# A change to a kernel

A Trainium2 kernel in Tile for eight cores. Each change is traced through the code before it is run; then its result is given, and at the end why.

## The inputs

From the reference program:

~~~python
kernel_name = 'mk_adj_resnorm_d2_adj_r2_710379'
~~~

The reference program's inputs, by name, type and shape, before any split over the cores:

~~~text
x: bfloat16 [4096, 128]
adj: bfloat16 [4096, 4096]
L0_gnn_x2: bfloat16 [4096, 128]
L0_gnn_eps1: bfloat16 [1]
L0_gnn_eps2: bfloat16 [1]
L0_gnn_W1: bfloat16 [3, 128, 128]
L0_gnn_b1: bfloat16 [3, 128]
L0_gnn_W2: bfloat16 [3, 128, 128]
L0_gnn_b2: bfloat16 [3, 128]
L0_gnn_Wm: bfloat16 [128, 256]
L0_gnn_bm: bfloat16 [128]
L1_gnn_W: bfloat16 [128, 128]
L1_gnn_b: bfloat16 [128]
~~~

## The kernel

This version passes the check below.

~~~python
import concourse.bass as bass
import concourse.tile as tile
from concourse import mybir
from concourse.masks import make_identity
BF = mybir.dt.bfloat16
F32 = mybir.dt.float32
ALU = mybir.AluOpType
ACT = mybir.ActivationFunctionType
NB = 4
GROUPS = [list(range(8))]
def input_shard_spec():
    return {}
def kernel(tc, ins, outs):
    nc = tc.nc
    adj, x, x2 = ins["adj"], ins["x"], ins["L0_gnn_x2"]
    out = outs[0]
    pid = nc.partition_id()
    adj_v = adj.rearrange("(a c r m e) (q k) -> r c e q m a k", a=4, c=2, r=8, m=32, e=2, q=4)
    x_v = [t.rearrange("(q c r m e) d -> q c m r (e d)", q=4, c=2, r=8, m=32, e=2) for t in (x, x2)]
    xo_v = x.rearrange("(q c r m e) d -> q r m c (e d)", q=4, c=2, r=8, m=32, e=2)
    out_v = out.rearrange("(q c r m e) d -> q c m r (e d)", q=4, c=2, r=8, m=32, e=2)
    with (
        tc.sbuf_pool(name="const", bufs=1) as cp,
        tc.sbuf_pool(name="nat", bufs=1) as npool,
        tc.sbuf_pool(name="work", bufs=3) as wp,
        tc.psum_pool(name="pacc", bufs=4) as pacc,
        tc.psum_pool(name="pmlp", bufs=2) as pmlp,
        tc.psum_pool(name="ptu", bufs=2) as ptu,
    ):
        adjT = cp.tile([128, 8, 2, NB, 128], F32, name="adjT")
        adjTb = adjT[:].bitcast(BF).rearrange("p r c b (i e) -> p r c b i e", e=2)
        xx = cp.tile([128, 2, 8, 2, 320], BF, name="xx")
        zall = [cp.tile([128, 8, 128], BF, name=f"zall{b}") for b in range(NB)]
        yall = [cp.tile([128, 8, 256], BF, name=f"yall{b}") for b in range(2)]
        w1n = cp.tile([96, 4, 128], BF, name="w1n")
        w2n = cp.tile([96, 4, 128], BF, name="w2n")
        wmn = cp.tile([128, 256], BF, name="wmn")
        wln = cp.tile([128, 128], BF, name="wln")
        brow = cp.tile([6, 128], BF, name="brow")
        bmrow = cp.tile([1, 256], BF, name="bmrow")
        blrow = cp.tile([1, 128], BF, name="blrow")
        epsb = cp.tile([128, 2], BF, name="epsb")
        xo = cp.tile([128, 4, 128], BF, name="xo")
        ident = cp.tile([128, 128], BF, name="ident")
        ones = cp.tile([128, 128], BF, name="ones")
        make_identity(nc, ident[:])
        nc.vector.memset(ones[:], 1.0)
        nc.vector.memset(xx[:, :, :, :, 31:32], 1.0)
        nc.vector.memset(xx[:, :, :, :, 288:289], 1.0)
        epsln = cp.tile([128, 1], F32, name="epsln")
        nc.vector.memset(epsln[:], 1e-5)
        def load_x(engs, h):
            for t in range(2):
                for q in range(4):
                    engs[(t * 4 + q) % len(engs)].dma_start(
                        xx[32 * q:32 * q + 32, t, :, h, 32:288], x_v[t][q, h])
        nats = {}
        def load_adj(engs, b, h0, h1):
            nat = npool.tile([128, 4, 512 * (h1 - h0)], BF, name=f"nat{b}_{h0}")
            for q in range(4):
                engs[q % len(engs)].dma_start(
                    nat[32 * q:32 * q + 32],
                    adj_v[bass.ds(pid, 1), b // 2, b % 2, q, :, :, 512 * h0:512 * h1].rearrange("o m a c -> (o m) a c"))
            nats[b, h0] = (nat, h1)
        def transpose_adj(b, h0):
            nat, h1 = nats[b, h0]
            src = nat[:].bitcast(F32).rearrange("p a (c k) -> p a c k", k=256)
            for h in range(h0, h1):
                for a in range(4):
                    nc.vector.transpose(adjT[:, :, h, b, 32 * a:32 * a + 32],
                                        src[:, a, h - h0, :].rearrange("p (r m) -> p r m", m=32))
        S, A, P = nc.sync, nc.scalar, nc.gpsimd
        load_adj([S, A], 0, 0, 1)
        load_x([S, A], 0)
        load_adj([S, A], 1, 0, 1)
        P.dma_start(w1n[:], ins["L0_gnn_W1"].rearrange("l o i -> (l o i)").rearrange("(p s i) -> p s i", p=96, s=4))
        P.dma_start(w2n[:], ins["L0_gnn_W2"].rearrange("l o i -> (l o i)").rearrange("(p s i) -> p s i", p=96, s=4))
        P.dma_start(wmn[:], ins["L0_gnn_Wm"][:, :])
        P.dma_start(wln[:], ins["L1_gnn_W"][:, :])
        P.dma_start(brow[0:3, :], ins["L0_gnn_b1"][:, :])
        P.dma_start(brow[3:6, :], ins["L0_gnn_b2"][:, :])
        P.dma_start(bmrow[:, 0:128], ins["L0_gnn_bm"][:].unsqueeze(0))
        P.dma_start(blrow[:], ins["L1_gnn_b"][:].unsqueeze(0))
        P.dma_start(epsb[:, 0:1], ins["L0_gnn_eps1"][:].unsqueeze(0).to_broadcast([128, 1]))
        P.dma_start(epsb[:, 1:2], ins["L0_gnn_eps2"][:].unsqueeze(0).to_broadcast([128, 1]))
        for q in range(4):
            P.dma_start(xo[32 * q:32 * q + 32].rearrange("m (c e) d -> m c (e d)", c=2),
                        xo_v[q, bass.ds(pid, 1)].rearrange("o m c k -> (o m) c k"))
        load_adj([S, A], 2, 0, 1)
        load_x([S, A], 1)
        load_adj([S, A], 0, 1, 2)
        load_adj([S, A], 1, 1, 2)
        load_adj([S, A], 2, 1, 2)
        load_adj([S, A], 3, 0, 2)
        with tc.collective(replica_groups=GROUPS, shared_outs=[t[:] for t in zall + yall], sems=6) as cc:
            w1T = cp.tile([128, 384], BF, name="w1T")
            w2T = cp.tile([128, 384], BF, name="w2T")
            wcat = cp.tile([128, 2, 256], BF, name="wcat")
            rx = cp.tile([128, 256], BF, name="rx")
            xoT = cp.tile([128, 4, 128], BF, name="xoT")
            bT = cp.tile([128, 6], F32, name="bT")
            bmT = cp.tile([128, 1], BF, name="bmT")
            wsum = cp.tile([128, 128], F32, name="wsum")
            blb = cp.tile([128, 128], F32, name="blb")
            for wn, wT in ((w1n, w1T), (w2n, w2T)):
                pw = pmlp.tile([128, 4, 96], BF, name="pw", tag="mlp")
                for s in range(4):
                    nc.tensor.transpose(pw[:, s, :], wn[:, s, :], ident[0:96, 0:96])
                nc.vector.tensor_copy(wT[:].rearrange("i (p s) -> i s p", s=4), pw[:])
            pw = pmlp.tile([128, 3, 128], BF, name="pw2", tag="mlp")
            nc.tensor.transpose(pw[:, 0, :], wmn[:, 0:128], ident[:])
            nc.tensor.transpose(pw[:, 1, :], wmn[:, 128:256], ident[:])
            nc.tensor.transpose(pw[:, 2, :], wln[:], ident[:])
            nc.vector.tensor_copy(wcat[:, :, 0:128], pw[:, 0:2, :])
            nc.vector.tensor_copy(rx[:, 128:256], pw[:, 2, :])
            nc.gpsimd.tensor_copy(rx[:, 0:128], ident[:])
            pw = pmlp.tile([128, 8], BF, name="pb", tag="mlp")
            nc.tensor.transpose(pw[:, 0:6], brow[:], ident[0:6, 0:6])
            nc.tensor.transpose(pw[:, 6:7], bmrow[:, 0:128], ident[0:1, 0:1])
            nc.vector.tensor_copy(bT[:], pw[:, 0:6])
            nc.vector.tensor_copy(bmT[:], pw[:, 6:7])
            pw = pmlp.tile([128, 4, 128], F32, name="pww", tag="mlp")
            nc.tensor.matmul(pw[:, 0, :], wmn[:, 0:128], rx[:, 128:256], start=True, stop=True)
            nc.tensor.matmul(pw[:, 1, :], wmn[:, 128:256], rx[:, 128:256], start=True, stop=True)
            nc.tensor.matmul(pw[:, 2, :], ones[:], rx[:, 128:256], start=True, stop=True)
            nc.tensor.matmul(pw[:, 3, :], ones[0:1, :], blrow[:], start=True, stop=True)
            nc.vector.tensor_copy(wcat[:, :, 128:256], pw[:, 0:2, :])
            nc.vector.tensor_copy(wsum[:], pw[:, 2, :])
            nc.vector.tensor_copy(blb[:], pw[:, 3, :])
            pw = pmlp.tile([1, 128], F32, name="pbm", tag="mlp")
            nc.tensor.matmul(pw[:], bmT[:], rx[:, 128:256], start=True, stop=True)
            nc.vector.tensor_copy(bmrow[:, 128:256], pw[:])
            eps2 = cp.tile([128, 2], F32, name="eps2")
            nc.vector.tensor_scalar_add(eps2[:], epsb[:], 2.0)
            pw = pmlp.tile([128, 4, 128], BF, name="pxo", tag="mlp")
            for b in range(4):
                nc.tensor.transpose(pw[:, b, :], xo[:, b, :], ident[:])
            nc.vector.tensor_copy(xoT[:], pw[:])
            z = cp.tile([128, NB, 128], BF, name="z")
            x1b = cp.tile([128, NB, 128], F32, name="x1b")
            y = cp.tile([128, NB, 128], BF, name="y")
            dcol = cp.tile([128, NB], F32, name="dcol")
            ndcol = cp.tile([128, NB], F32, name="ndcol")
            accs = {}
            def l0(b, h):
                if b not in accs:
                    accs[b] = pacc.tile([128, 2, 130], F32, name="acc", tag="acc")
                acc = accs[b]
                for r in range(8):
                    for e in range(2):
                        nc.tensor.matmul(acc[:, :, e:e + 129], adjTb[:, r, h, b, :, e],
                                         xx[:, :, r, h, 31 + 129 * e:160 + 129 * e],
                                         start=(h == 0 and r == 0 and e == 0), stop=(h == 1 and r == 7 and e == 1),
                                         skip_group_check=True)
            def mlp(b):
                acc = accs[b]
                h = wp.tile([128, 2, 128], BF, name="h")
                nc.scalar.activation(h[:, 0, :], acc[:, 0, 1:129], ACT.Copy, scale=eps2[:, 0:1])
                nc.vector.tensor_scalar_mul(h[:, 1, :], acc[:, 1, 1:129], eps2[:, 1:2])
                deg = wp.tile([128, 5], F32, name="deg")
                nc.vector.tensor_copy(deg[:, 4:5], acc[:, 1, 0:1])
                nc.vector.scalar_tensor_tensor(deg[:, 0:1], acc[:, 1, 129:130], 1.0, deg[:, 4:5], ALU.add, ALU.add)
                nc.vector.tensor_scalar(deg[:, 1:2], deg[:, 0:1], 1e-30, None, ALU.max)
                nc.scalar.activation(deg[:, 2:3], deg[:, 1:2], ACT.Sqrt)
                nc.vector.reciprocal(deg[:, 3:4], deg[:, 2:3])
                nc.vector.scalar_tensor_tensor(dcol[:, b:b + 1], deg[:, 0:1], 0.0, deg[:, 3:4], ALU.is_gt, ALU.mult)
                nc.vector.tensor_scalar_mul(ndcol[:, b:b + 1], dcol[:, b:b + 1], -1.0)
                tu = ptu.tile([128, 256], F32, name="tu", tag="tu")
                nc.tensor.matmul(tu[:], xoT[:, b, :], rx[:], start=True, stop=False)
                nc.tensor.matmul(tu[:], ones[0:1, :], bmrow[:], start=False, stop=False)
                pt = pmlp.tile([128, 2, 128], BF, name="pt", tag="mlp")
                nc.tensor.transpose(pt[:, 0, :], h[:, 0, :], ident[:])
                nc.tensor.transpose(pt[:, 1, :], h[:, 1, :], ident[:])
                hT = wp.tile([128, 2, 128], BF, name="hT")
                nc.vector.tensor_copy(hT[:], pt[:])
                for l in range(3):
                    pm = pmlp.tile([128, 2, 128], F32, name="pm", tag="mlp")
                    nc.tensor.matmul(pm[:, 0, :], w1T[:, l * 128:(l + 1) * 128], hT[:, 0, :], start=True, stop=True)
                    nc.tensor.matmul(pm[:, 1, :], w2T[:, l * 128:(l + 1) * 128], hT[:, 1, :], start=True, stop=True)
                    hT = wp.tile([128, 2, 128], BF, name="hT")
                    nc.scalar.activation(hT[:, 0, :], pm[:, 0, :], ACT.Relu, bias=bT[:, l:l + 1])
                    nc.vector.tensor_scalar(hT[:, 1, :], pm[:, 1, :], bT[:, 3 + l:4 + l], 0.0, ALU.add, ALU.max)
                nc.tensor.matmul(tu[:], hT[:, 0, :], wcat[:, 0, :], start=False, stop=False)
                nc.tensor.matmul(tu[:], hT[:, 1, :], wcat[:, 1, :], start=False, stop=True)
                st = wp.tile([128, 6], F32, name="st")
                nc.vector.bn_stats(st[:], tu[:, 0:128])
                mv = wp.tile([128, 2], F32, name="mv")
                nc.vector.bn_aggr(mv[:], st[:])
                sr = wp.tile([128, 3], F32, name="sr")
                nc.scalar.activation(sr[:, 0:1], mv[:, 1:2], ACT.Sqrt, bias=epsln[:])
                u = wp.tile([128, 128], F32, name="u")
                nc.vector.scalar_tensor_tensor(u[:], wsum[:], mv[:, 0:1], tu[:, 128:256], ALU.mult, ALU.subtract)
                nc.vector.reciprocal(sr[:, 1:2], sr[:, 0:1])
                nc.vector.tensor_scalar(z[:, b, :], u[:], sr[:, 1:2], ndcol[:, b:b + 1], ALU.mult, ALU.mult)
                x1 = wp.tile([128, 128], F32, name="x1")
                nc.vector.tensor_scalar(x1[:], tu[:, 0:128], mv[:, 0:1], sr[:, 1:2], ALU.subtract, ALU.mult)
                nc.gpsimd.tensor_add(x1b[:, b, :], x1[:], blb[:])
                inc = cc.remote_dma_broadcast_einops(zall[b][:], z[:, b, :], remote_sem=cc.sems[b], repeat="R p f -> S p R f")
                cc.wait_inc(cc.sems[b], inc, acquire=[zall[b][:]])
            pouts = {}
            def l1(b, q):
                if q not in pouts:
                    pouts[q] = pacc.tile([128, 128], F32, name="pout", tag="acc")
                    nc.tensor.matmul(pouts[q][:], ident[:], z[:, q, :], start=True, stop=False, skip_group_check=True)
                for r in range(8):
                    nc.tensor.matmul(pouts[q][:], adjTb[:, r, b // 2, q, :, b % 2], zall[b][:, r, :],
                                     start=False, stop=(b == NB - 1 and r == 7), skip_group_check=True)
            def final(q):
                t = wp.tile([128, 128], F32, name="t")
                nc.vector.scalar_tensor_tensor(t[:], pouts[q][:], dcol[:, q:q + 1], x1b[:, q, :], ALU.mult, ALU.add)
                st = wp.tile([128, 6], F32, name="st")
                nc.vector.bn_stats(st[:], t[:])
                mv = wp.tile([128, 2], F32, name="mv")
                nc.vector.bn_aggr(mv[:], st[:])
                sr = wp.tile([128, 3], F32, name="sr")
                nc.scalar.activation(sr[:, 0:1], mv[:, 1:2], ACT.Sqrt, bias=epsln[:])
                nc.vector.reciprocal(sr[:, 1:2], sr[:, 0:1])
                nc.vector.tensor_scalar(y[:, q, :], t[:], mv[:, 0:1], sr[:, 1:2], ALU.subtract, ALU.mult)
                if q % 2:
                    c = q // 2
                    inc = cc.remote_dma_broadcast_einops(yall[c][:], y[:, q - 1:q + 1, :].rearrange("p e d -> p (e d)"),
                                                         remote_sem=cc.sems[4 + c], repeat="R p f -> S p R f")
                    cc.wait_inc(cc.sems[4 + c], inc, acquire=[yall[c][:]])
                    for k in range(4):
                        [nc.sync, nc.scalar][k % 2].dma_start(out_v[k, c], yall[c][32 * k:32 * k + 32])
            transpose_adj(0, 0)
            l0(0, 0)
            transpose_adj(1, 0)
            l0(1, 0)
            transpose_adj(2, 0)
            l0(2, 0)
            transpose_adj(0, 1)
            l0(0, 1)
            transpose_adj(1, 1)
            mlp(0)
            l0(1, 1)
            transpose_adj(2, 1)
            mlp(1)
            l0(2, 1)
            transpose_adj(3, 0)
            mlp(2)
            l0(3, 0)
            l0(3, 1)
            mlp(3)
            for b in range(NB):
                for q in range(NB):
                    l1(b, q)
            for q in range(NB):
                final(q)
~~~

## The check

Each version is built for the chip and then run in the instruction-level simulator with its race detector on. The run must end, and the outputs must be finite and agree with the reference within bounds. A version can fail by a data race, a semaphore race, a deadlock, NaN or inf, wrong values, a read of memory that it has not written, or a refusal by the build. The simulator fills memory that was never written with NaN and refuses most reads of bytes that still belong to an earlier tile. Tile gives a tile its slot at its first write; tiles of one tag take their slots in the order in which the code first writes them, while other ready work may be reordered; a deadlock over slots is found when the kernel is built.

## Change 1, to the kernel above

~~~diff
--- before.py
+++ after.py
@@ -11,25 +11,27 @@
 def input_shard_spec():
     return {}
 def kernel(tc, ins, outs):
+    with tc.manual_schedule():
+        kernel_body(tc, ins, outs)
+def kernel_body(tc, ins, outs):
     nc = tc.nc
     adj, x, x2 = ins["adj"], ins["x"], ins["L0_gnn_x2"]
     out = outs[0]
-    pid = nc.partition_id()
-    adj_v = adj.rearrange("(a c r m e) (q k) -> r c e q m a k", a=4, c=2, r=8, m=32, e=2, q=4)
-    x_v = [t.rearrange("(q c r m e) d -> q c m r (e d)", q=4, c=2, r=8, m=32, e=2) for t in (x, x2)]
-    xo_v = x.rearrange("(q c r m e) d -> q r m c (e d)", q=4, c=2, r=8, m=32, e=2)
-    out_v = out.rearrange("(q c r m e) d -> q c m r (e d)", q=4, c=2, r=8, m=32, e=2)
+    S, A, P = nc.sync, nc.scalar, nc.gpsimd
+    adj_v = adj.rearrange("(o a m r e) (c q k) -> r o e c q m a k", o=2, a=4, m=32, r=8, e=2, c=2, q=4)
+    x_v = [t.rearrange("(c p j e) d -> c p j (e d)", c=2, p=128, j=8, e=2) for t in (x, x2)]
+    xo_v = x.rearrange("(c p r e) d -> r p c (e d)", c=2, p=128, r=8, e=2)
+    out_v = out.rearrange("(c p r e) d -> c p r (e d)", c=2, p=128, r=8, e=2)
     with (
         tc.sbuf_pool(name="const", bufs=1) as cp,
-        tc.sbuf_pool(name="nat", bufs=1) as npool,
         tc.sbuf_pool(name="work", bufs=3) as wp,
         tc.psum_pool(name="pacc", bufs=4) as pacc,
         tc.psum_pool(name="pmlp", bufs=2) as pmlp,
-        tc.psum_pool(name="ptu", bufs=2) as ptu,
+        tc.psum_pool(name="ptu", bufs=1) as ptu,
     ):
         adjT = cp.tile([128, 8, 2, NB, 128], F32, name="adjT")
         adjTb = adjT[:].bitcast(BF).rearrange("p r c b (i e) -> p r c b i e", e=2)
-        xx = cp.tile([128, 2, 8, 2, 320], BF, name="xx")
+        xx = cp.tile([128, 2, 2, 8, 320], BF, name="xx")
         zall = [cp.tile([128, 8, 128], BF, name=f"zall{b}") for b in range(NB)]
         yall = [cp.tile([128, 8, 256], BF, name=f"yall{b}") for b in range(2)]
         w1n = cp.tile([96, 4, 128], BF, name="w1n")
@@ -41,170 +43,201 @@
         blrow = cp.tile([1, 128], BF, name="blrow")
         epsb = cp.tile([128, 2], BF, name="epsb")
         xo = cp.tile([128, 4, 128], BF, name="xo")
+        wtmp = cp.tile([128, 1], F32, name="wtmp")
         ident = cp.tile([128, 128], BF, name="ident")
         ones = cp.tile([128, 128], BF, name="ones")
-        make_identity(nc, ident[:])
+        half = cp.tile([128, 1], F32, name="half")
+        epsln = cp.tile([128, 1], F32, name="epsln")
+        zero = cp.tile([128, 1], F32, name="zero")
+        nat = [[cp.tile([128, 4, 512], BF, name=f"nat{b}_{c}") for c in range(2)] for b in range(NB)]
+        tus = [ptu.tile([128, 2, 256], F32, name=f"tu{k}") for k in range(2)]
+        def load_x(eng, t, c, g):
+            eng.dma_start(xx[:, t, c, 4 * g:4 * g + 4, 32:288], x_v[t][c, :, 4 * g:4 * g + 4, :])
+        def load_adj(eng, pid, b, c, qs):
+            for q in qs:
+                eng.dma_start(
+                    nat[b][c][32 * q:32 * q + 32],
+                    adj_v[bass.ds(pid, 1), b // 2, b % 2, c, q].rearrange("o m a k -> (o m) a k"))
         nc.vector.memset(ones[:], 1.0)
         nc.vector.memset(xx[:, :, :, :, 31:32], 1.0)
         nc.vector.memset(xx[:, :, :, :, 288:289], 1.0)
-        epsln = cp.tile([128, 1], F32, name="epsln")
+        nc.vector.memset(half[:], 0.5)
         nc.vector.memset(epsln[:], 1e-5)
-        def load_x(engs, h):
-            for t in range(2):
-                for q in range(4):
-                    engs[(t * 4 + q) % len(engs)].dma_start(
-                        xx[32 * q:32 * q + 32, t, :, h, 32:288], x_v[t][q, h])
-        nats = {}
-        def load_adj(engs, b, h0, h1):
-            nat = npool.tile([128, 4, 512 * (h1 - h0)], BF, name=f"nat{b}_{h0}")
-            for q in range(4):
-                engs[q % len(engs)].dma_start(
-                    nat[32 * q:32 * q + 32],
-                    adj_v[bass.ds(pid, 1), b // 2, b % 2, q, :, :, 512 * h0:512 * h1].rearrange("o m a c -> (o m) a c"))
-            nats[b, h0] = (nat, h1)
-        def transpose_adj(b, h0):
-            nat, h1 = nats[b, h0]
-            src = nat[:].bitcast(F32).rearrange("p a (c k) -> p a c k", k=256)
-            for h in range(h0, h1):
-                for a in range(4):
-                    nc.vector.transpose(adjT[:, :, h, b, 32 * a:32 * a + 32],
-                                        src[:, a, h - h0, :].rearrange("p (r m) -> p r m", m=32))
-        S, A, P = nc.sync, nc.scalar, nc.gpsimd
-        load_adj([S, A], 0, 0, 1)
-        load_x([S, A], 0)
-        load_adj([S, A], 1, 0, 1)
+        nc.vector.memset(zero[:], 0.0)
+        load_x(S, 0, 0, 0)
+        pida = A.partition_id()
+        load_x(S, 1, 0, 0)
+        pids = S.partition_id()
+        pidp = P.partition_id()
+        load_adj(A, pida, 0, 0, (0, 1, 2, 3))
+        A.activation(wtmp[:], half[:], ACT.Sqrt)
+        load_x(S, 0, 0, 1)
+        load_x(S, 1, 0, 1)
+        load_adj(S, pids, 1, 0, (0, 1))
+        load_adj(P, pidp, 1, 0, (2, 3))
+        make_identity(nc, ident[:])
+        load_adj(S, pids, 2, 0, (0, 1))
+        load_adj(P, pidp, 2, 0, (2, 3))
+        load_adj(S, pids, 3, 0, (0, 1))
         P.dma_start(w1n[:], ins["L0_gnn_W1"].rearrange("l o i -> (l o i)").rearrange("(p s i) -> p s i", p=96, s=4))
         P.dma_start(w2n[:], ins["L0_gnn_W2"].rearrange("l o i -> (l o i)").rearrange("(p s i) -> p s i", p=96, s=4))
+        load_adj(P, pidp, 3, 0, (2, 3))
         P.dma_start(wmn[:], ins["L0_gnn_Wm"][:, :])
         P.dma_start(wln[:], ins["L1_gnn_W"][:, :])
         P.dma_start(brow[0:3, :], ins["L0_gnn_b1"][:, :])
         P.dma_start(brow[3:6, :], ins["L0_gnn_b2"][:, :])
+        P.dma_start(epsb[:, 0:1], ins["L0_gnn_eps1"][:].unsqueeze(0).to_broadcast([128, 1]))
+        P.dma_start(epsb[:, 1:2], ins["L0_gnn_eps2"][:].unsqueeze(0).to_broadcast([128, 1]))
         P.dma_start(bmrow[:, 0:128], ins["L0_gnn_bm"][:].unsqueeze(0))
         P.dma_start(blrow[:], ins["L1_gnn_b"][:].unsqueeze(0))
-        P.dma_start(epsb[:, 0:1], ins["L0_gnn_eps1"][:].unsqueeze(0).to_broadcast([128, 1]))
-        P.dma_start(epsb[:, 1:2], ins["L0_gnn_eps2"][:].unsqueeze(0).to_broadcast([128, 1]))
-        for q in range(4):
-            P.dma_start(xo[32 * q:32 * q + 32].rearrange("m (c e) d -> m c (e d)", c=2),
-                        xo_v[q, bass.ds(pid, 1)].rearrange("o m c k -> (o m) c k"))
-        load_adj([S, A], 2, 0, 1)
-        load_x([S, A], 1)
-        load_adj([S, A], 0, 1, 2)
-        load_adj([S, A], 1, 1, 2)
-        load_adj([S, A], 2, 1, 2)
-        load_adj([S, A], 3, 0, 2)
+        P.dma_start(xo[:].rearrange("p (c e) d -> p c (e d)", c=2),
+                    xo_v[bass.ds(pidp, 1)].rearrange("o p c k -> (o p) c k"))
+        load_x(S, 0, 1, 0)
+        load_x(S, 1, 1, 0)
+        load_adj(S, pids, 0, 1, (0, 1))
+        load_adj(P, pidp, 0, 1, (2, 3))
+        load_x(S, 0, 1, 1)
+        load_x(S, 1, 1, 1)
+        for b in range(1, NB):
+            load_adj(S, pids, b, 1, (0, 1))
+            load_adj(P, pidp, b, 1, (2, 3))
         with tc.collective(replica_groups=GROUPS, shared_outs=[t[:] for t in zall + yall], sems=6) as cc:
             w1T = cp.tile([128, 384], BF, name="w1T")
             w2T = cp.tile([128, 384], BF, name="w2T")
             wcat = cp.tile([128, 2, 256], BF, name="wcat")
             rx = cp.tile([128, 256], BF, name="rx")
+            wlc = cp.tile([128, 128], BF, name="wlc")
+            wmean = cp.tile([128, 2], F32, name="wmean")
             xoT = cp.tile([128, 4, 128], BF, name="xoT")
             bT = cp.tile([128, 6], F32, name="bT")
             bmT = cp.tile([128, 1], BF, name="bmT")
-            wsum = cp.tile([128, 128], F32, name="wsum")
             blb = cp.tile([128, 128], F32, name="blb")
-            for wn, wT in ((w1n, w1T), (w2n, w2T)):
-                pw = pmlp.tile([128, 4, 96], BF, name="pw", tag="mlp")
-                for s in range(4):
-                    nc.tensor.transpose(pw[:, s, :], wn[:, s, :], ident[0:96, 0:96])
-                nc.vector.tensor_copy(wT[:].rearrange("i (p s) -> i s p", s=4), pw[:])
-            pw = pmlp.tile([128, 3, 128], BF, name="pw2", tag="mlp")
-            nc.tensor.transpose(pw[:, 0, :], wmn[:, 0:128], ident[:])
-            nc.tensor.transpose(pw[:, 1, :], wmn[:, 128:256], ident[:])
-            nc.tensor.transpose(pw[:, 2, :], wln[:], ident[:])
-            nc.vector.tensor_copy(wcat[:, :, 0:128], pw[:, 0:2, :])
-            nc.vector.tensor_copy(rx[:, 128:256], pw[:, 2, :])
-            nc.gpsimd.tensor_copy(rx[:, 0:128], ident[:])
-            pw = pmlp.tile([128, 8], BF, name="pb", tag="mlp")
-            nc.tensor.transpose(pw[:, 0:6], brow[:], ident[0:6, 0:6])
-            nc.tensor.transpose(pw[:, 6:7], bmrow[:, 0:128], ident[0:1, 0:1])
-            nc.vector.tensor_copy(bT[:], pw[:, 0:6])
-            nc.vector.tensor_copy(bmT[:], pw[:, 6:7])
-            pw = pmlp.tile([128, 4, 128], F32, name="pww", tag="mlp")
-            nc.tensor.matmul(pw[:, 0, :], wmn[:, 0:128], rx[:, 128:256], start=True, stop=True)
-            nc.tensor.matmul(pw[:, 1, :], wmn[:, 128:256], rx[:, 128:256], start=True, stop=True)
-            nc.tensor.matmul(pw[:, 2, :], ones[:], rx[:, 128:256], start=True, stop=True)
-            nc.tensor.matmul(pw[:, 3, :], ones[0:1, :], blrow[:], start=True, stop=True)
-            nc.vector.tensor_copy(wcat[:, :, 128:256], pw[:, 0:2, :])
-            nc.vector.tensor_copy(wsum[:], pw[:, 2, :])
-            nc.vector.tensor_copy(blb[:], pw[:, 3, :])
-            pw = pmlp.tile([1, 128], F32, name="pbm", tag="mlp")
-            nc.tensor.matmul(pw[:], bmT[:], rx[:, 128:256], start=True, stop=True)
-            nc.vector.tensor_copy(bmrow[:, 128:256], pw[:])
             eps2 = cp.tile([128, 2], F32, name="eps2")
-            nc.vector.tensor_scalar_add(eps2[:], epsb[:], 2.0)
-            pw = pmlp.tile([128, 4, 128], BF, name="pxo", tag="mlp")
-            for b in range(4):
-                nc.tensor.transpose(pw[:, b, :], xo[:, b, :], ident[:])
-            nc.vector.tensor_copy(xoT[:], pw[:])
             z = cp.tile([128, NB, 128], BF, name="z")
             x1b = cp.tile([128, NB, 128], F32, name="x1b")
             y = cp.tile([128, NB, 128], BF, name="y")
             dcol = cp.tile([128, NB], F32, name="dcol")
-            ndcol = cp.tile([128, NB], F32, name="ndcol")
             accs = {}
-            def l0(b, h):
+            def warmup(n):
+                pd = pmlp.tile([128, 128], F32, name="pd", tag="mlp")
+                for _ in range(n):
+                    nc.tensor.matmul(pd[:], ones[:], ones[:], start=True, stop=True)
+            def transpose_adj(b, c):
+                src = nat[b][c][:].bitcast(F32).rearrange("p a (m j) -> p a j m", j=8)
+                dst = adjT[:, :, c, b, :].rearrange("p j (a m) -> p a j m", a=4)
+                for g in range(2):
+                    for a in range(4):
+                        nc.vector.transpose(dst[:, a, 4 * g:4 * g + 4], src[:, a, 4 * g:4 * g + 4])
+            def l0(b, c, js):
                 if b not in accs:
                     accs[b] = pacc.tile([128, 2, 130], F32, name="acc", tag="acc")
                 acc = accs[b]
-                for r in range(8):
+                for j in js:
                     for e in range(2):
-                        nc.tensor.matmul(acc[:, :, e:e + 129], adjTb[:, r, h, b, :, e],
-                                         xx[:, :, r, h, 31 + 129 * e:160 + 129 * e],
-                                         start=(h == 0 and r == 0 and e == 0), stop=(h == 1 and r == 7 and e == 1),
+                        nc.tensor.matmul(acc[:, :, e:e + 129], adjTb[:, j, c, b, :, e],
+                                         xx[:, :, c, j, 31 + 129 * e:160 + 129 * e],
+                                         start=(c == 0 and j == 0 and e == 0), stop=(c == 1 and j == 7 and e == 1),
                                          skip_group_check=True)
+            def weights1():
+                for wn, wT in ((w1n, w1T), (w2n, w2T)):
+                    pw = pmlp.tile([128, 4, 96], BF, name="pw", tag="mlp")
+                    for s in range(4):
+                        nc.tensor.transpose(pw[:, s, :], wn[:, s, :], ident[0:96, 0:96])
+                    A.copy(wT[:].rearrange("i (p s) -> i s p", s=4), pw[:])
+            def weights2():
+                nc.vector.tensor_reduce(wmean[:, 0:1], wln[:], mybir.AxisListType.X, ALU.add)
+                nc.vector.tensor_scalar_mul(wmean[:, 1:2], wmean[:, 0:1], 1.0 / 128)
+                nc.vector.tensor_scalar(wlc[:], wln[:], wmean[:, 1:2], None, ALU.subtract)
+                nc.vector.tensor_scalar_add(eps2[:], epsb[:], 2.0)
+                pw = pmlp.tile([128, 3, 128], BF, name="pw2", tag="mlp")
+                nc.tensor.transpose(pw[:, 0, :], wmn[:, 0:128], ident[:])
+                nc.tensor.transpose(pw[:, 1, :], wmn[:, 128:256], ident[:])
+                nc.tensor.transpose(pw[:, 2, :], wlc[:], ident[:])
+                pw2 = pmlp.tile([128, 8], BF, name="pb", tag="mlp")
+                nc.tensor.transpose(pw2[:, 0:6], brow[:], ident[0:6, 0:6])
+                nc.tensor.transpose(pw2[:, 6:7], bmrow[:, 0:128], ident[0:1, 0:1])
+                A.copy(rx[:, 128:256], pw[:, 2, :])
+                A.copy(wcat[:, :, 0:128], pw[:, 0:2, :])
+                A.copy(bmT[:], pw2[:, 6:7])
+                A.copy(bT[:], pw2[:, 0:6])
+                P.tensor_copy(rx[:, 0:128], ident[:])
+            def weights3():
+                pw = pmlp.tile([128, 4, 128], F32, name="pww", tag="mlp")
+                nc.tensor.matmul(pw[:, 0, :], wmn[:, 0:128], rx[:, 128:256], start=True, stop=True)
+                nc.tensor.matmul(pw[:, 1, :], wmn[:, 128:256], rx[:, 128:256], start=True, stop=True)
+                nc.tensor.matmul(pw[:, 2, :], ones[0:1, :], blrow[:], start=True, stop=True)
+                nc.tensor.matmul(pw[0:1, 3, :], bmT[:], rx[:, 128:256], start=True, stop=True)
+                A.copy(bmrow[:, 128:256], pw[0:1, 3, :])
+                A.copy(wcat[:, :, 128:256], pw[:, 0:2, :])
+                A.copy(blb[:], pw[:, 2, :])
+                pw = pmlp.tile([128, 4, 128], BF, name="pxo", tag="mlp")
+                for b in range(4):
+                    nc.tensor.transpose(pw[:, b, :], xo[:, b, :], ident[:])
+                A.copy(xoT[:], pw[:])
+            def prefill():
+                for b in range(4):
+                    tu = tus[b // 2]
+                    nc.tensor.matmul(tu[:, b % 2, :], xoT[:, b, :], rx[:], start=(b % 2 == 0), stop=False,
+                                     skip_group_check=True)
+                    nc.tensor.matmul(tu[:, b % 2, :], ones[0:1, :], bmrow[:], start=False, stop=False,
+                                     skip_group_check=True)
+            def rsqrt(dst, src, eps):
+                A.activation(dst, src, ACT.Sqrt, bias=eps)
+                nc.vector.reciprocal(dst, dst)
             def mlp(b):
                 acc = accs[b]
+                tu = tus[b // 2][:, b % 2, :]
                 h = wp.tile([128, 2, 128], BF, name="h")
-                nc.scalar.activation(h[:, 0, :], acc[:, 0, 1:129], ACT.Copy, scale=eps2[:, 0:1])
-                nc.vector.tensor_scalar_mul(h[:, 1, :], acc[:, 1, 1:129], eps2[:, 1:2])
-                deg = wp.tile([128, 5], F32, name="deg")
-                nc.vector.tensor_copy(deg[:, 4:5], acc[:, 1, 0:1])
-                nc.vector.scalar_tensor_tensor(deg[:, 0:1], acc[:, 1, 129:130], 1.0, deg[:, 4:5], ALU.add, ALU.add)
-                nc.vector.tensor_scalar(deg[:, 1:2], deg[:, 0:1], 1e-30, None, ALU.max)
-                nc.scalar.activation(deg[:, 2:3], deg[:, 1:2], ACT.Sqrt)
-                nc.vector.reciprocal(deg[:, 3:4], deg[:, 2:3])
-                nc.vector.scalar_tensor_tensor(dcol[:, b:b + 1], deg[:, 0:1], 0.0, deg[:, 3:4], ALU.is_gt, ALU.mult)
-                nc.vector.tensor_scalar_mul(ndcol[:, b:b + 1], dcol[:, b:b + 1], -1.0)
-                tu = ptu.tile([128, 256], F32, name="tu", tag="tu")
-                nc.tensor.matmul(tu[:], xoT[:, b, :], rx[:], start=True, stop=False)
-                nc.tensor.matmul(tu[:], ones[0:1, :], bmrow[:], start=False, stop=False)
+                A.activation(h[:, 0, :], acc[:, 0, 1:129], ACT.Copy, scale=eps2[:, 0:1])
+                A.activation(h[:, 1, :], acc[:, 1, 1:129], ACT.Copy, scale=eps2[:, 1:2])
+                yield
                 pt = pmlp.tile([128, 2, 128], BF, name="pt", tag="mlp")
                 nc.tensor.transpose(pt[:, 0, :], h[:, 0, :], ident[:])
                 nc.tensor.transpose(pt[:, 1, :], h[:, 1, :], ident[:])
                 hT = wp.tile([128, 2, 128], BF, name="hT")
-                nc.vector.tensor_copy(hT[:], pt[:])
+                A.copy(hT[:], pt[:])
+                deg = wp.tile([128, 4], F32, name="deg")
+                A.activation(deg[:, 0:2], acc[:, 0, 0:130:129], ACT.Identity, bias=half[:])
+                P.tensor_scalar(deg[:, 2:3], deg[:, 0:1], deg[:, 1:2], 1e-30, ALU.add, ALU.max)
+                rsqrt(deg[:, 3:4], deg[:, 2:3], zero[:])
+                P.tensor_scalar(dcol[:, b:b + 1], deg[:, 2:3], 1e-30, deg[:, 3:4], ALU.is_gt, ALU.mult)
+                yield
                 for l in range(3):
                     pm = pmlp.tile([128, 2, 128], F32, name="pm", tag="mlp")
                     nc.tensor.matmul(pm[:, 0, :], w1T[:, l * 128:(l + 1) * 128], hT[:, 0, :], start=True, stop=True)
                     nc.tensor.matmul(pm[:, 1, :], w2T[:, l * 128:(l + 1) * 128], hT[:, 1, :], start=True, stop=True)
                     hT = wp.tile([128, 2, 128], BF, name="hT")
-                    nc.scalar.activation(hT[:, 0, :], pm[:, 0, :], ACT.Relu, bias=bT[:, l:l + 1])
-                    nc.vector.tensor_scalar(hT[:, 1, :], pm[:, 1, :], bT[:, 3 + l:4 + l], 0.0, ALU.add, ALU.max)
-                nc.tensor.matmul(tu[:], hT[:, 0, :], wcat[:, 0, :], start=False, stop=False)
-                nc.tensor.matmul(tu[:], hT[:, 1, :], wcat[:, 1, :], start=False, stop=True)
+                    A.activation(hT[:, 0, :], pm[:, 0, :], ACT.Relu, bias=bT[:, l:l + 1])
+                    if b == 3:
+                        nc.vector.tensor_scalar(hT[:, 1, :], pm[:, 1, :], bT[:, 3 + l:4 + l], 0.0, ALU.add, ALU.max)
+                    else:
+                        A.activation(hT[:, 1, :], pm[:, 1, :], ACT.Relu, bias=bT[:, 3 + l:4 + l])
+                    yield
+                nc.tensor.matmul(tu, hT[:, 0, :], wcat[:, 0, :], start=False, stop=False, skip_group_check=True)
+                nc.tensor.matmul(tu, hT[:, 1, :], wcat[:, 1, :], start=False, stop=True, skip_group_check=True)
                 st = wp.tile([128, 6], F32, name="st")
                 nc.vector.bn_stats(st[:], tu[:, 0:128])
                 mv = wp.tile([128, 2], F32, name="mv")
                 nc.vector.bn_aggr(mv[:], st[:])
                 sr = wp.tile([128, 3], F32, name="sr")
-                nc.scalar.activation(sr[:, 0:1], mv[:, 1:2], ACT.Sqrt, bias=epsln[:])
-                u = wp.tile([128, 128], F32, name="u")
-                nc.vector.scalar_tensor_tensor(u[:], wsum[:], mv[:, 0:1], tu[:, 128:256], ALU.mult, ALU.subtract)
-                nc.vector.reciprocal(sr[:, 1:2], sr[:, 0:1])
-                nc.vector.tensor_scalar(z[:, b, :], u[:], sr[:, 1:2], ndcol[:, b:b + 1], ALU.mult, ALU.mult)
-                x1 = wp.tile([128, 128], F32, name="x1")
-                nc.vector.tensor_scalar(x1[:], tu[:, 0:128], mv[:, 0:1], sr[:, 1:2], ALU.subtract, ALU.mult)
-                nc.gpsimd.tensor_add(x1b[:, b, :], x1[:], blb[:])
+                rsqrt(sr[:, 0:1], mv[:, 1:2], epsln[:])
+                nc.vector.tensor_scalar(z[:, b, :], tu[:, 128:256], sr[:, 0:1], dcol[:, b:b + 1], ALU.mult, ALU.mult)
                 inc = cc.remote_dma_broadcast_einops(zall[b][:], z[:, b, :], remote_sem=cc.sems[b], repeat="R p f -> S p R f")
                 cc.wait_inc(cc.sems[b], inc, acquire=[zall[b][:]])
+                P.tensor_scalar(sr[:, 1:2], mv[:, 0:1], sr[:, 0:1], -1.0, ALU.mult, ALU.mult)
+                x1 = wp.tile([128, 128], F32, name="x1")
+                A.activation(x1[:], tu[:, 0:128], ACT.Identity, scale=sr[:, 0:1], bias=sr[:, 1:2])
+                P.tensor_add(x1b[:, b, :], x1[:], blb[:])
+                yield
             pouts = {}
             def l1(b, q):
                 if q not in pouts:
                     pouts[q] = pacc.tile([128, 128], F32, name="pout", tag="acc")
-                    nc.tensor.matmul(pouts[q][:], ident[:], z[:, q, :], start=True, stop=False, skip_group_check=True)
+                if b == NB - 1:
+                    nc.tensor.matmul(pouts[q][:], ident[:], z[:, q, :], start=False, stop=False, skip_group_check=True)
                 for r in range(8):
                     nc.tensor.matmul(pouts[q][:], adjTb[:, r, b // 2, q, :, b % 2], zall[b][:, r, :],
-                                     start=False, stop=(b == NB - 1 and r == 7), skip_group_check=True)
+                                     start=(b == 0 and r == 0), stop=(b == NB - 1 and r == 7), skip_group_check=True)
             def final(q):
                 t = wp.tile([128, 128], F32, name="t")
                 nc.vector.scalar_tensor_tensor(t[:], pouts[q][:], dcol[:, q:q + 1], x1b[:, q, :], ALU.mult, ALU.add)
@@ -213,37 +246,57 @@
                 mv = wp.tile([128, 2], F32, name="mv")
                 nc.vector.bn_aggr(mv[:], st[:])
                 sr = wp.tile([128, 3], F32, name="sr")
-                nc.scalar.activation(sr[:, 0:1], mv[:, 1:2], ACT.Sqrt, bias=epsln[:])
-                nc.vector.reciprocal(sr[:, 1:2], sr[:, 0:1])
-                nc.vector.tensor_scalar(y[:, q, :], t[:], mv[:, 0:1], sr[:, 1:2], ALU.subtract, ALU.mult)
+                rsqrt(sr[:, 0:1], mv[:, 1:2], epsln[:])
+                P.tensor_scalar(sr[:, 1:2], mv[:, 0:1], sr[:, 0:1], -1.0, ALU.mult, ALU.mult)
+                A.activation(y[:, q, :], t[:], ACT.Identity, scale=sr[:, 0:1], bias=sr[:, 1:2])
                 if q % 2:
                     c = q // 2
                     inc = cc.remote_dma_broadcast_einops(yall[c][:], y[:, q - 1:q + 1, :].rearrange("p e d -> p (e d)"),
                                                          remote_sem=cc.sems[4 + c], repeat="R p f -> S p R f")
                     cc.wait_inc(cc.sems[4 + c], inc, acquire=[yall[c][:]])
-                    for k in range(4):
-                        [nc.sync, nc.scalar][k % 2].dma_start(out_v[k, c], yall[c][32 * k:32 * k + 32])
+                    S.dma_start(out_v[c], yall[c][:])
+            def run(steps, *gens):
+                for s in steps:
+                    s()
+                    for g in gens:
+                        next(g, None)
+            warmup(40)
             transpose_adj(0, 0)
-            l0(0, 0)
+            l0(0, 0, range(8))
             transpose_adj(1, 0)
-            l0(1, 0)
+            l0(1, 0, range(8))
             transpose_adj(2, 0)
-            l0(2, 0)
+            l0(2, 0, range(8))
+            weights1()
+            transpose_adj(3, 0)
+            weights2()
+            l0(3, 0, range(8))
+            weights3()
             transpose_adj(0, 1)
-            l0(0, 1)
-            transpose_adj(1, 1)
-            mlp(0)
-            l0(1, 1)
-            transpose_adj(2, 1)
-            mlp(1)
-            l0(2, 1)
-            transpose_adj(3, 0)
-            mlp(2)
-            l0(3, 0)
-            l0(3, 1)
-            mlp(3)
-            for b in range(NB):
-                for q in range(NB):
+            l0(0, 1, range(4))
+            prefill()
+            l0(0, 1, range(4, 8))
+            m = [mlp(b) for b in range(NB)]
+            next(m[0])
+            for b in (1, 2, 3):
+                transpose_adj(b, 1)
+                for k in range(4):
+                    l0(b, 1, (2 * k, 2 * k + 1))
+                    if b > 1:
+                        next(m[b - 2], None)
+                    next(m[b - 1], None)
+                next(m[b])
+                for g in m[b - 1:b]:
+                    next(g, None)
+            for q in range(4):
+                l1(0, q)
+                next(m[2], None)
+                next(m[3], None)
+            next(m[3], None)
+            for b in (1, 2):
+                for q in range(4):
                     l1(b, q)
-            for q in range(NB):
+                    next(m[3], None)
+            for q in range(4):
+                l1(3, q)
                 final(q)
~~~

### Trace

1. Hunks in order.
 - `kernel` wraps `kernel_body` in `tc.manual_schedule()`.
 - `adj_v`, `x_v`, `xo_v`, `out_v` get a new node numbering.
 - `npool` goes. `nat` becomes 8 tiles in `cp`. `xx` becomes [128, 2, 2, 8, 320].
 - `ptu` drops to bufs=1 with two named tiles `tu0`, `tu1`.
 - New tiles: `wtmp`, `half`, `zero`, `wlc`, `wmean`. `wsum`, `ndcol` and `u` go.
 - Loads are reissued on S, A and P with one partition id per engine.
 - `warmup` is added, weight preparation is split in three, and `prefill` writes all of `tus` early.
 - `mlp` becomes a generator. Degree, LayerNorm and `z` are recomputed differently.
 - `l1` opens its group on the first adjacency matmul and adds `z` at b=3.
 - `final` uses P and A, output is one DMA per `c`, and the driver interleaves generators.

2. Does the numbering agree everywhere? A core's row for block b is `(o a m r e)`: o*2048 + (32a+m)*16 + 2r + e, with o=b//2, e=b%2. `xo_v` "(c p r e)" gives c*2048 + 16p + 2r + e, and `xo` index (c e) equals b. Columns "(c q k)" have k=512; as F32 pairs "(m j)", the column is c*2048 + (32q+m)*16 + 2j + e. `x_v` "(c p j e)" gives c*2048 + 16p + 2j + e with p=32q+m. These agree.

3. Does the transpose land correctly? `src[:, a, 4g:4g+4]` is [128, 4, 32], m stepping 8 pairs. Each 32×32 block swaps rows m (inside quadrant q) with column index m'. `dst` is `adjT[:, j, c, b, 32a+m]` at partition 32q+m'. So `adjTb[:, j, c, b, :, e]` is [column node p, row i], the wanted stationary operand. Both operands are 4-byte SBUF. Two g and four a cover all eight j.

4. Does `l1` read matching data? `zall[b][:, r, :]` holds core r's block b, nodes (b//2)*2048 + 16p + 2r + b%2. The weights `adjTb[:, r, b // 2, q, :, b % 2]` have c=b//2, j=r, e=b%2. They match. `yall[c][p, r, (e d)]` matches `out_v[c]`.

5. Is the degree right, reading `acc[:, 0, 0:130:129]` instead of stream 1? The memsets at columns 31 and 288 cover both t. For e=0, `acc` column 0 takes xx column 31; for e=1, columns 1..129 take 160..288, so column 129 takes the ones at 288. Adding `half` twice gives the old +1. Column 129's bit is clear after the start at c=0, j=0, e=0, so its first write overwrites. One `acc` is 1040 bytes, inside a bank.

6. PSUM: `pacc` 4, `pmlp` 2, `tu0` and `tu1` one each at 2*256*4 = 2048 bytes. That totals 8 banks. SBUF: `adjT` 32 KiB, `nat` 32 KiB, `xx` 20 KiB, `zall`+`yall` 16 KiB, with small remainder, far below 208 KiB.

7. Do two groups in one `tu` bank destroy each other? `start=(b % 2 == 0)`: b=0 clears the bank's bits and fills columns 0..255; its bias adds. b=1 has start False on columns 256..511, whose bits are clear, so it overwrites, then its bias adds. `mlp` adds with start False. The Trainium skill's PSUM page gives precisely this idiom: the first-matmul flag once per bank, disjoint columns. b=2, 3 repeat it in `tu1`. Later DVE and ACT reads of one half against PE writes to the other are same-tile bank accesses, which Tile serializes.

8. `pww`: four start=True matmuls in one bank, each a complete group. The clear touches bits, not data, so all four survive to the copies. `pw[0:1, 3, :]` writes partition 0 and only that partition is read.

9. Generators and slots of `hT` (3). Steps: s1 `h`; s2 `pt`, `hT`, degree; s3 to s5 layers; s6 `tu`, `z`, broadcast.
 - b=1: m0 runs s2..s5 for k=0..3, then m1 s1, then m0 s6.
 - b=2: m0 ends at k=0, m1 runs s2..s5, then m2 s1, then m1 s6.
 - b=3: likewise with m2, then m3 s1, then m2 s6.
 - `l1(0, q)` loop: m2 ends, m3 s2..s5; then m3 s6.
 Only one generator holds live `hT` tiles at a time; at most two are live. `mlp`-tag tiles open and are read within one step; `pw2` and `pb` together use two slots. `pd` is written and never read, so its last write releases it.

10. `acc` slots: `l1(0, 0)` takes the slot of `accs[0]`, last read in m0 s2, long before. `l1(0, 3)` needs `accs[3]`, last read by the degree activation in m3 s2, written into the program after `l1(0, 0)`. PE reaches `l1(0, 3)` with those reads already earlier in program order and dependent only on earlier PE work. No cycle.

11. Can `cc.wait_inc`, now ahead of `P.tensor_scalar(sr[:, 1:2]...)`, stall cores mutually? Its engine is not printed; take the worst case, P. Each core's send for b precedes its wait for b and depends on local work and on waits for smaller b. `dcol` for b=1 on P follows the b=0 wait, which every core's already issued send satisfies. By induction this ends, also for `cc.sems[4 + c]`.

12. `l1` group: `start=(b == 0 and r == 0)` clears the own bank, later trips add, and the identity matmul at b=3 adds `z[:, q, :]`. All four `z` slices exist by m3 s6, which precedes b=1. The stop is at b=3, r=7, then `final(q)` reads.

13. LayerNorm fold: `wlc` is W minus its row mean, so h·wlc = hW − mean(h)·ΣW, equal to the old `wsum` form. `z` = tu*rs*dcol drops both negations. `sr[:, 1:2]` = −mean*rs is the Identity bias for x1 and y. `is_gt 1e-30` after `max 1e-30` still zeroes an empty degree. Signs agree.

14. Engine legality: P's compute touches `deg`, `dcol`, `sr`, `mv`, `x1`, `x1b`, `blb`, `rx`, `ident`, all SBUF. ACT and DVE writes from these paths go to SBUF. Pointer scalars `sr` and `dcol` share F32. `tensor_reduce` outputs F32. The positional order of its axis and op arguments cannot be confirmed from the code shown, nor can `A.partition_id()`.

15. First reads: `half`, `zero`, `epsln` are memset earlier; `ident` precedes `weights1`; `bmrow[:, 128:256]` and `xoT` are written in `weights3`, before `prefill`; `rx[:, 0:128]` is copied in `weights2`. `pida`, `pids` and `pidp` are each used only on their own engine.

16. Weighing: no fault found. The riskiest new access is the shared `tu` bank, closed by `start=(b % 2 == 0)` with disjoint halves. What remains is builder acceptance of the manual schedule and new calls. The forecast is a pass.

Verdict before the run: it passes the check (chance of passing: 80 in 100).

### Result

The version passed the check.

## Why change 1 passed

A near version read memory that it had not written, or went out of bounds:

~~~text
concourse.bass_interp.WorkerFailure: Worker process crashed during simulation: 1 (exit code 1), 2 (exit code 1), 3 (exit code 1), 4 (exit code 1), 5 (exit code 1), 6 (exit code 1), 7 (exit code 1)
Worker 1 raised RuntimeError: Attempt to read data for sbuf tensor z_226 (id: 48) accessed memory that's uninitialized
(The other workers' errors are in this exception's `raised`, and on stderr.)
~~~

From that version to this one:

~~~diff
--- before.py
+++ after.py
@@ -234,8 +234,9 @@
                 if q not in pouts:
                     pouts[q] = pacc.tile([128, 128], F32, name="pout", tag="acc")
-                    nc.tensor.matmul(pouts[q][:], ident[:], z[:, q, :], start=True, stop=False, skip_group_check=True)
+                if b == NB - 1:
+                    nc.tensor.matmul(pouts[q][:], ident[:], z[:, q, :], start=False, stop=False, skip_group_check=True)
                 for r in range(8):
                     nc.tensor.matmul(pouts[q][:], adjTb[:, r, b // 2, q, :, b % 2], zall[b][:, r, :],
-                                     start=False, stop=(b == NB - 1 and r == 7), skip_group_check=True)
+                                     start=(b == 0 and r == 0), stop=(b == NB - 1 and r == 7), skip_group_check=True)
             def final(q):
                 t = wp.tile([128, 128], F32, name="t")
~~~

The easiest place to break was the moment `l1` reads `z`. The driver runs `l1(0, q)` while `m[3]` is still under way. `m[3]` takes its first step, which fills `h`, at the end of the `b == 3` trip of the driver loop. In the `l1(0, q)` loop it takes the next four steps, and only the `next(m[3], None)` after that loop writes `z[:, 3, :]`. Slices 0 to 2 are already written by then.

The near version put `matmul(pouts[q][:], ident[:], z[:, q, :], start=True, ...)` under `if q not in pouts:`, so it ran at b=0. `l1(0, 3)` then read `z[:, 3, :]` before any write. The message names the tensor `z_226` and no slice; the driver order leaves slice 3 as the only one unwritten at that read.

This version guards the matmul with `if b == NB - 1:`, after every `z` slice is written, and opens the group with `start=(b == 0 and r == 0)` on the first adjacency matmul, so the later identity matmul only adds. The rule comes from the check's wording and the message: a version can fail by a read of memory that it has not written, and here this matmul's read of `z` was refused. In the earlier passing kernel the same early matmul was protected because `mlp(3)` stood before the whole `l1` loop.

On a chip. No chip run of this version is shown, and a pass in the simulator leaves that open.

The trace in hindsight. The forecast was right. Step 12 decided it: it places `z[:, q, :]` at b=3 and the last write of `z` in the sixth step of `m[3]`, before b=1. Step 9 gives the generator order behind it, and it recounts correctly. Step 16 instead ranked the shared `tu` bank as riskiest, although the near failure lay in the `z` read.

Step 11 rested on a guessed engine for `cc.wait_inc`; by default it executes nothing and holds no engine, so its worst case cannot occur. Step 14 left `tensor_reduce` argument order and `A.partition_id()` open; the pass settles that both are accepted.

To carry over. When later matmuls are interleaved with a generator that is still producing an operand, count the generator's steps to find the write of each slice, and compare it with the first read of that slice.
